# A change to a kernel

A Trainium2 kernel in Tile for eight cores. Each change is traced through the code before it is run; then its result is given, and at the end why.

## The inputs

From the reference program:

~~~python
kernel_name = 'mk_adj_preln_d2_adj_r2_c84d4b'
_drawn_inputs = setup_float32
def setup_float32(seed: int=0):
    np.random.seed(seed)
    _w = jnp.asarray
    def _rec_inputs():
        import jax
        import jax.numpy as jnp
        _gk = jax.random.key(0)
        x = -9.806e-05 + 1 * jax.random.normal(jax.random.fold_in(_gk, 1), (4096, 128), jnp.float32)
        _a = jax.random.bernoulli(jax.random.fold_in(_gk, 2), 0.00390625, (4096, 4096))
        _a = jnp.logical_or(_a, jnp.swapaxes(_a, -1, -2))
        _a = jnp.logical_or(_a, jnp.eye(4096, dtype=bool))
        _af = _a.astype(jnp.float32)
        _af = _af * jax.random.uniform(jax.random.fold_in(_gk, 3), (4096, 4096), jnp.float32, 0.05, 1)
        adj = _af
        return (x, adj)
    x, adj = _rec_inputs()
    def _L0_gnn_setup():
        import jax, jax.numpy as jnp
        import numpy as np
        def _lap_mul(A, x):
            d = 1.0 / jnp.sqrt(jnp.sum(A, axis=-1))
            return d[:, None] * (A @ (d[:, None] * x))
        key = jax.random.key(0)
        k1, k2, k3, k4, k5, k6 = jax.random.split(key, 6)
        N, D_IN, D_OUT = (2048, 128, 128)
        x = jax.random.normal(k1, (N, D_IN), dtype=jnp.float32)
        A = jax.random.uniform(k2, (N, N), dtype=jnp.float32)
        s1 = 1.0 / np.sqrt(D_IN)
        W1 = jax.random.uniform(k3, (D_IN, D_OUT), minval=-s1, maxval=s1, dtype=jnp.float32)
        b1 = jax.random.uniform(k4, (D_OUT,), minval=-s1, maxval=s1, dtype=jnp.float32)
        W2 = jax.random.uniform(k5, (D_IN, D_OUT), minval=-s1, maxval=s1, dtype=jnp.float32)
        b2 = jax.random.uniform(k6, (D_OUT,), minval=-s1, maxval=s1, dtype=jnp.float32)
        return {'x': x, 'A': A, 'W1': W1, 'b1': b1, 'W2': W2, 'b2': b2, 'sigma': 1, 'k': 4}
    _L0_gnn_all = _L0_gnn_setup()
    _L0_gnn_in = {k: v for k, v in _L0_gnn_all.items() if k in ('W1', 'b1', 'W2', 'b2')}
    del _L0_gnn_all
    def _L1_gnn_setup():
        import jax, jax.numpy as jnp
        import numpy as np
        N = 8192
        F_IN = 128
        F_OUT = 128
        key = jax.random.key(0)
        k1, k2, k3, k4 = jax.random.split(key, 4)
        x = jax.random.normal(k1, (N, F_IN), dtype=jnp.float32)
        adj = jax.random.uniform(k2, (N, N), dtype=jnp.float32)
        bound = 1.0 / np.sqrt(2 * F_IN)
        W = jax.random.uniform(k3, (F_OUT, 2 * F_IN), minval=-bound, maxval=bound, dtype=jnp.float32)
        b = jax.random.uniform(k4, (F_OUT,), minval=-bound, maxval=bound, dtype=jnp.float32)
        return {'x': x, 'adj': adj, 'W': W, 'b': b}
    _L1_gnn_all = _L1_gnn_setup()
    _L1_gnn_in = {k: v for k, v in _L1_gnn_all.items() if k in ('W', 'b')}
    del _L1_gnn_all
    return {'x': x, 'adj': adj, 'L0_gnn_W1': _L0_gnn_in['W1'], 'L0_gnn_b1': _L0_gnn_in['b1'], 'L0_gnn_W2': _L0_gnn_in['W2'], 'L0_gnn_b2': _L0_gnn_in['b2'], 'L1_gnn_W': _L1_gnn_in['W'], 'L1_gnn_b': _L1_gnn_in['b']}
def setup_float32(seed=0):
    import zlib
    import numpy as np
    out = dict(_drawn_inputs(seed))
    spreads = {}
    factors = {'L0_gnn_W1': 5.883, 'L0_gnn_b1': 8.0, 'L1_gnn_b': 5.22}
    for name, (base, spread) in spreads.items():
        noise = np.random.default_rng([zlib.crc32(name.encode()), seed]).standard_normal(out[name].shape)
        drawn = base * np.exp(spread * noise) if base else spread * noise
        out[name] = jnp.asarray(drawn.astype(out[name].dtype))
    for name, factor in factors.items():
        out[name] = (out[name] * factor).astype(out[name].dtype)
    return out
def setup_inputs():
    return {k: jnp.asarray(v).astype(jnp.bfloat16) for k, v in setup_float32(0).items()}
~~~

## The kernel

This version passes the check below.

~~~python
from concourse import mybir, bass
bf = mybir.dt.bfloat16
f32 = mybir.dt.float32
u32 = mybir.dt.uint32
u16 = mybir.dt.uint16
i32 = mybir.dt.int32
AF = mybir.ActivationFunctionType
OP = mybir.AluOpType
AX = mybir.AxisListType
GRP = [list(range(8))]
def input_shard_spec():
    ax = ("core_a", "core_b", "hbm")
    return {"x": (ax, None), "adj": (ax, None)}
def kernel(tc, ins, outs):
    nc = tc.nc
    x, adj, W, b = ins["x"], ins["adj"], ins["L1_gnn_W"], ins["L1_gnn_b"]
    W1, b1, W2, b2 = ins["L0_gnn_W1"], ins["L0_gnn_b1"], ins["L0_gnn_W2"], ins["L0_gnn_b2"]
    out = outs[0]
    V, S_, P, E = nc.vector, nc.scalar, nc.gpsimd, nc.tensor
    nc.scalar.preload_act_table_set("natural_log_exp_and_others")
    u2d = nc.dram_tensor("u2d", [4096, 128], bf)
    with tc.sbuf_pool(name="sb", bufs=1) as sb, tc.sbuf_pool(name="pa", bufs=4) as pa_, tc.psum_pool(name="sc", bufs=3) as psc, \
            tc.psum_pool(name="bk", bufs=1) as pbk, tc.manual_schedule():
        T = lambda n, s, d=bf: sb.tile(list(s), d, name=n)
        R4 = range(4)
        PS = lambda s, d=f32: psc.tile(list(s), d, name="sc", tag="sc")
        BK = lambda i, s, d=f32: pbk.tile(list(s), d, name=f"bk{i}", tag=f"bk{i}")
        u1a = [T(f"u1a{t}", [128, 8, 128]) for t in R4]
        zTa = [T(f"zTa{h}", [128, 8, 256]) for h in range(2)]
        auga = [T(f"auga{h}", [128, 8, 128]) for h in range(2)]
        v2a = [T(f"v2a{t}", [128, 8, 130]) for t in R4]
        ga = [T(f"ga{t}", [128, 8, 128]) for t in R4]
        x2a = [T(f"x2a{h}", [128, 8, 2, 128]) for h in range(2)]
        u2v = u2d[:, :].rearrange("(r p t) f -> r p (t f)", p=128, t=4)
        shared = [u2v] + [a[:] for a in u1a + zTa + auga + v2a + ga + x2a]
        with tc.collective(replica_groups=GRP, shared_outs=shared, sems=19) as cc:
            sems = list(cc.sems)
            def send(dst, src, pat):
                r = sems.pop(0)
                inc = cc.remote_dma_broadcast_einops(dst, src, remote_sem=r, repeat=pat)
                cc.wait_inc(r, inc, acquire=[dst])
            xt = T("xt", [128, 4, 128])
            nc.sync.dma_start(out=xt[:], in_=x[:, :].rearrange("(p t) f -> p t f", t=4))
            w12 = T("w12", [128, 256])
            nc.scalar.dma_start(out=w12[:, 0:128], in_=W1[:, :])
            nc.scalar.dma_start(out=w12[:, 128:256], in_=W2[:, :])
            A = [[None, None] for _ in R4]
            av = adj[:, :].rearrange("(p t) (h j) -> t h p j", t=4, h=2)
            def load_a(t, hf):
                A[t][hf] = pa_.tile([128, 2048], bf, name="A", tag="A")
                nc.sync.dma_start(out=A[t][hf][:], in_=av[t, hf])
            bb3 = T("bb3", [128, 3, 128])
            for t, hf in ((0, 0), (0, 1), (1, 0), (1, 1)):
                load_a(t, hf)
            wl = T("wl", [128, 256])
            S_.dma_start(out=wl[:], in_=W[:, :])
            wm = T("wm", [128, 512])
            V.memset(wm[:], 0.0)
            epsc = T("epsc", [128, 1], f32)
            V.memset(epsc[:], 1e-5)
            epsd = T("epsd", [128, 1], f32)
            V.memset(epsd[:], 1e-10)
            u2 = T("u2", [128, 4, 130])
            V.memset(u2[:, :, 128:130], 1.0)
            sel = T("sel", [128, 2, 128])
            V.memset(sel[:], 0.0)
            for g in R4:
                V.memset(sel[32 * g:32 * g + 6, 1], -0.5)
            for g in R4:
                V.memset(sel[32 * g:32 * g + 3, 1], 0.0)
                V.memset(sel[32 * g:32 * g + 3, 0], -0.5)
            rep = [T(f"rep{h}", [128, 4, 32]) for h in range(2)]
            for h in range(2):
                V.memset(rep[h][:], 0.0)
            ident = T("ident", [128, 128])
            P.memset(ident[:], 0.0)
            P.affine_select(out=ident[:], in_=ident[:], compare_op=OP.not_equal, fill=1.0, base=0,
                            pattern=[[-1, 128]], channel_multiplier=1)
            it4 = T("it4", [128, 128, 4], u16)
            P.iota(it4[:], pattern=[[4, 128], [0, 4]], base=0, channel_multiplier=0, allow_small_or_imprecise_dtypes=True)
            itc = T("itc", [128, 4, 8], f32)
            P.iota(itc[:], pattern=[[1, 4], [512, 8]], base=0, channel_multiplier=0, allow_small_or_imprecise_dtypes=True)
            K = [[T(f"K{h}{i}", [128, 2048], i32) for i in range(2)] for h in range(2)]
            def iota_k(h, i):
                P.iota(K[h][i][:], pattern=[[512, 8], [1, 2], [4, 128]], base=2 * h, channel_multiplier=0)
            iota_k(0, 0)
            pwm = PS([128, 2, 512])
            for i in range(9):
                E.matmul(pwm[:, i % 2], lhsT=wm[:, 0:128], rhs=wm[:], start=True, stop=True)
            hc = T("hc", [128, 4, 128])
            hT = T("hT", [128, 4, 128])
            st = T("st", [128, 4, 6], f32)
            mv = T("mv", [128, 4, 2], f32)
            lnv = T("lnv", [128, 4], f32)
            rstd = T("rstd", [128, 4], f32)
            for t in R4:
                V.bn_stats(st[:, t], xt[:, t])
            for t in R4:
                V.bn_aggr(mv[:, t], st[:, t])
            for t in R4:
                V.tensor_scalar(hc[:, t], xt[:, t], mv[:, t, 0:1], 0.0, OP.subtract, OP.max)
            S_.activation(lnv[:], mv[:, :, 1], AF.Ln, bias=epsc[:], scale=1.0)
            S_.activation(rstd[:], lnv[:], AF.Exp, scale=-0.5)
            S_.mul(lnv[:], lnv[:], -0.5)
            AT = [[T(f"AT{t}{hf}", [128, 16, 128]) for hf in range(2)] for t in R4]
            rsp = T("rsp", [128, 4, 2], f32)
            rs = T("rs", [128, 4], f32)
            lnr = T("lnr", [128, 4], f32)
            d = T("d", [128, 4], f32)
            dr = T("dr", [128, 4], f32)
            u12 = T("u12", [128, 4, 256])
            junk = T("junk", [128, 2048])
            u1s = [T(f"u1s{t}", [128, 128]) for t in R4]
            pz = [BK(i, [128, 2, 128]) for i in range(2)]
            started = set()
            def unit(acc, key, src, tp, t, last=False):
                for R in range(8):
                    E.matmul(acc, lhsT=AT[t][R // 4][:, (R % 4) * 4 + tp, :], rhs=src[tp][:, R, 0:128],
                             start=key not in started, stop=last and R == 7, skip_group_check=True)
                    started.add(key)
            def zunit(tp, t):
                unit(pz[t // 2][:, t % 2], ("z", t // 2), u1a, tp, t, last=tp == 3 and t % 2 == 1)
            def trans(t, hf, nv, mid=None, ucopy=False):
                a = A[t][hf]
                a4 = a[:].rearrange("p (r q t) -> p r t q", r=4, t=4)
                pt = PS([128, 16, 128], bf)
                for c in range(16):
                    if c == 8 and mid:
                        mid()
                    E.transpose(pt[:, c], a4[:, c // 4, c % 4], ident[:])
                V.tensor_scalar(junk[:], a[:], 1.0, 0.0, OP.mult, OP.add, accum_out=rsp[:, t, hf:hf + 1])
                if ucopy:
                    V.tensor_copy(u12[:, :, 0:128], pu[:, :, 0:128])
                if hf == 1:
                    S_.activation(lnr[:, t:t + 1], rsp[:, t, 0:1], AF.Ln, bias=rsp[:, t, 1:2], scale=1.0)
                    S_.activation(dr[:, t:t + 1], lnr[:, t:t + 1], AF.Exp, scale=-0.5, bias=lnv[:, t:t + 1])
                if ucopy:
                    S_.copy(u12[:, :, 128:256], pu[:, :, 128:256])
                if nv:
                    V.tensor_copy(AT[t][hf][:, 0:8], pt[:, 0:8])
                else:
                    S_.copy(AT[t][hf][:, 0:8], pt[:, 0:8])
                S_.copy(AT[t][hf][:, 8:16], pt[:, 8:16])
                if hf == 1:
                    P.tensor_scalar(u1s[t][:], u12[:, t, 0:128], dr[:, t:t + 1], None, OP.mult)
                    S_.activation(d[:, t:t + 1], lnr[:, t:t + 1], AF.Exp, scale=-0.5)
                    send(u1a[t][:], u1s[t][:], "R p f -> S p R f")
            iota_k(0, 1)
            iota_k(1, 0)
            pu = PS([128, 4, 256])
            ph = PS([128, 4, 128], bf)
            for t in R4:
                E.transpose(ph[:, t], hc[:, t], ident[:])
            S_.copy(hT[:], ph[:])
            def umm():
                for t in R4:
                    E.matmul(pu[:, t], lhsT=hT[:, t], rhs=w12[:], start=True, stop=True)
            trans(0, 0, 0, mid=umm)
            load_a(2, 0)
            trans(0, 1, 1, ucopy=True)
            load_a(2, 1)
            iota_k(1, 1)
            trans(1, 0, 1)
            load_a(3, 0)
            trans(1, 1, 1)
            load_a(3, 1)
            for i, v in enumerate((b1, b2, b)):
                nc.sync.dma_start(out=bb3[:, i], in_=v[:].partition_broadcast(128))
            trans(2, 0, 0)
            trans(2, 1, 1)
            zunit(0, 0)
            trans(3, 0, 1)
            zunit(0, 1)
            trans(3, 1, 1)
            zunit(1, 0)
            zunit(1, 1)
            for t in R4:
                V.tensor_scalar(u2[:, t, 0:128], u12[:, t, 128:256], rstd[:, t:t + 1], None, OP.mult)
            send(u2v, u2[:, :, 0:128], "R p t f -> S R p (t f)")
            wlT = T("wlT", [128, 2, 128])
            pw = PS([128, 2, 128], bf)
            for t in range(2):
                E.transpose(pw[:, t], wl[:, t * 128:(t + 1) * 128], ident[:])
            S_.copy(wlT[:], pw[:])
            for tp, t in ((0, 2), (1, 2), (2, 0), (2, 1)):
                zunit(tp, t)
            V.tensor_tensor(out=rs[:], in0=rsp[:, :, 0], in1=rsp[:, :, 1], op=OP.add)
            b1f = T("b1f", [128, 128], f32)
            V.tensor_copy(b1f[:], bb3[:, 0])
            xb2 = T("xb2", [128, 4, 128], f32)
            P.tensor_tensor(out=xb2[:], in0=xt[:], in1=bb3[:, 1].unsqueeze(1).to_broadcast([128, 4, 128]), op=OP.add)
            zTs = [T(f"zTs{h}", [128, 256]) for h in range(2)]
            nsq = T("nsq", [128, 4], f32)
            zz = [T(f"z{h}", [128, 2, 128]) for h in range(2)]
            q3 = [T(f"q3{h}", [128, 2, 3], f32) for h in range(2)]
            def zpost_a(h):
                y = T(f"y{h}", [128, 2, 128], f32)
                z, q = zz[h], q3[h]
                for i in range(2):
                    t = 2 * h + i
                    V.scalar_tensor_tensor(out=y[:, i], in0=pz[h][:, i], scalar=d[:, t:t + 1], in1=b1f[:], op0=OP.mult, op1=OP.add)
                V.scalar_tensor_tensor(out=z[:], in0=y[:], scalar=0.1, in1=y[:], op0=OP.mult, op1=OP.max)
                zj = T(f"zj{h}", [128, 2, 128], f32)
                S_.activation(zj[:, 0], z[:, 0], AF.Square, accum_out=q[:, 0, 0:1])
                V.scalar_tensor_tensor(out=zj[:, 1], in0=z[:, 1], scalar=1.0, in1=z[:, 1], op0=OP.mult, op1=OP.mult, accum_out=q[:, 1, 0:1])
            def zpost_b(h):
                z, q = zz[h], q3[h]
                pzt = PS([128, 2, 128], bf)
                for i in range(2):
                    E.transpose(pzt[:, i], z[:, i], ident[:])
                S_.copy(zTs[h][:], pzt[:].rearrange("p a b -> p (a b)"))
                send(zTa[h][:], zTs[h][:], "R p f -> S p R f")
            def zpost_c(h):
                q = q3[h]
                qh = q[:].rearrange("p a k -> p (a k)").bitcast(bf).rearrange("p (a k two) -> p a k two", k=3, two=2)[:, :, :, 1]
                for i in range(2):
                    V.tensor_tensor(out=q[:, :, i + 1], in0=q[:, :, i], in1=qh[:, :, i], op=OP.subtract)
                V.tensor_copy(rep[h][:, :, 0:6].rearrange("p g (a k) -> p g a k", k=3), qh.unsqueeze(1).to_broadcast([128, 4, 2, 3]))
                pa = PS([128, 128], bf)
                E.transpose(pa[:], rep[h][:].rearrange("p a b -> p (a b)"), ident[:])
                aug = T(f"aug{h}", [128, 128])
                V.tensor_copy(aug[:], pa[:])
                V.tensor_scalar(nsq[:, 2 * h:2 * h + 2], q[:, :, 0], -0.5 - 2.0 ** -23, None, OP.mult)
                send(auga[h][:], aug[:], "R p f -> S p R f")
            zunit(3, 0)
            zunit(3, 1)
            zpost_a(0)
            for tp, t in ((2, 2), (0, 3), (1, 3)):
                zunit(tp, t)
            zpost_b(0)
            zpost_c(0)
            for tp, t in ((2, 3), (3, 2), (3, 3)):
                zunit(tp, t)
            zpost_a(1)
            m16 = T("m16", [128, 4, 3, 8], f32)
            m8 = T("m8", [128, 4, 8], f32)
            S = T("S", [128, 4, 4], f32)
            ssum = T("ssum", [128, 4], f32)
            d2 = T("d2", [128, 4], f32)
            idx = T("idx", [128, 4, 4], u32)
            G = [T(f"G{t}", [128, 4, 128]) for t in R4]
            v2s = [T(f"v2s{t}", [128, 130]) for t in R4]
            mvv = m8[:].rearrange("p t k -> p (t k)").bitcast(bf).rearrange("p (t k two) -> p t k two", t=4, two=2)
            muv = m8[:].rearrange("p t k -> p (t k)").bitcast(u16).rearrange("p (t k two) -> p t k two", t=4, two=2)
            pm = None
            def scores(h, t, mid, between=None):
                kb = K[h][t % 2]
                kv = kb[:].bitcast(bf).rearrange("p (j two) -> p j two", two=2)
                zl = zTs[t // 2][:, (t % 2) * 128:(t % 2 + 1) * 128]
                ps = [PS([128, 2, 512]) for _ in range(2)]
                for q in range(2):
                    for r in range(2):
                        R = q * 4 + r * 2
                        E.matmul(ps[q][:, r], lhsT=zl, rhs=zTa[h][:, R:R + 2], start=True, stop=False, skip_group_check=True)
                if between:
                    between()
                for tt in range(2):
                    for j in range(4):
                        pv = ps[j // 2][:, j % 2].rearrange("p (a t q) -> p a t q", a=2, t=2)
                        E.matmul(pv[:, :, tt], lhsT=sel[32 * j:32 * j + 32, tt], rhs=auga[h][32 * j:32 * j + 32, 2 * j:2 * j + 2],
                                 start=False, stop=tt == 1, skip_group_check=True, tile_position=(32 * j, 0))
                for q in range(2):
                    S_.activation(kv[:, q * 1024:(q + 1) * 1024, 1], ps[q][:].rearrange("p a b -> p (a b)"),
                                  AF.Identity, bias=nsq[:, t:t + 1], scale=1.0)
                    if mid is not None:
                        chain(mid, q)
            def topk(h, t):
                kb = K[h][t % 2][:].bitcast(f32)
                if h == 0 and t == 0:
                    V.max(out=m16[:, t, 0], in_=kb[:, 0:1024])
                    V.max(out=m16[:, t, 2], in_=kb[:, 1024:2048])
                else:
                    V.max(out=m16[:, t, h], in_=kb)
            def merge(t):
                V.max(out=m8[:, t], in_=m16[:, t, 0:3 if t == 0 else 2].rearrange("p a b -> p (a b)"))
                V.tensor_scalar(S[:, t], mvv[:, t, 0:4, 1], -2.0, 0.0, OP.mult, OP.max)
                V.tensor_copy(idx[:, t], muv[:, t, 0:4, 0])
            def chain(t, q):
                if q == 0:
                    S_.activation(S[:, t], S[:, t], AF.Ln, bias=epsd[:], scale=1.0)
                    S_.activation(S[:, t], S[:, t], AF.Exp, scale=0.5)
                    S_.activation(S[:, t], S[:, t], AF.Exp, scale=-0.5, accum_out=ssum[:, t:t + 1])
                else:
                    S_.activation(d2[:, t:t + 1], ssum[:, t:t + 1], AF.Ln, bias=rs[:, t:t + 1], scale=1.0)
                    S_.activation(d2[:, t:t + 1], d2[:, t:t + 1], AF.Exp, scale=-0.5)
            def v2send(t):
                V.tensor_scalar(v2s[t][:], u2[:, t], d2[:, t:t + 1], None, OP.mult)
                send(v2a[t][:], v2s[t][:], "R p f -> S p R f")
            def gath(t, ks):
                for k in ks:
                    P.indirect_dma_start(out=G[t][:, k], out_offset=None, in_=u2d[:, :],
                                         in_offset=bass.IndirectOffsetOnAxis(ap=idx[:, t, k:k + 1], axis=0))
            def munit(tp):
                for t in R4:
                    unit(pm[t // 2][:, t % 2], ("m", t // 2), v2a, tp, t)
            jp = T("jp", [128, 4, 4], u16)
            jc = T("jc", [128, 4, 4], u32)
            jcf = T("jcf", [128, 4, 4], f32)
            msk = T("msk", [128, 16, 32], f32)
            OH = [T(f"OH{t}", [128, 128, 4]) for t in R4]
            OHT = [T(f"OHT{t}", [128, 4, 128]) for t in R4]
            fl = lambda a: a[:].rearrange("p a b -> p (a b)")
            def onehot(t):
                V.tensor_scalar(jp[:, t], muv[:, t, 0:4, 0], 508, None, OP.bitwise_and)
                V.tensor_tensor(out=OH[t][:], in0=it4[:], in1=jp[:, t].unsqueeze(1).to_broadcast([128, 128, 4]), op=OP.is_equal)
            def oht(t, eng):
                po = PS([128, 4, 128], bf)
                for k in R4:
                    E.transpose(po[:, k], OH[t][:, :, k], ident[:])
                eng(OHT[t][:], po[:])
            def v2sendp(t):
                P.tensor_scalar(v2s[t][:], u2[:, t], d2[:, t:t + 1], None, OP.mult)
                send(v2a[t][:], v2s[t][:], "R p f -> S p R f")
            def warm(n):
                for _ in range(n):
                    E.matmul(wps[:], lhsT=wm[:, 0:128], rhs=wm[:], start=True, stop=True)
            scores(0, 0, None, between=lambda: zpost_b(1))
            zpost_c(1)
            wps = BK(1, [128, 512])
            scores(0, 1, None)
            topk(0, 0)
            warm(1)
            scores(1, 0, None)
            topk(0, 1)
            warm(1)
            scores(1, 1, None)
            topk(1, 0)
            merge(0)
            gath(0, R4)
            warm(1)
            scores(0, 2, None)
            topk(1, 1)
            merge(1)
            warm(1)
            scores(1, 2, 0)
            v2sendp(0)
            gath(1, R4)
            topk(0, 2)
            onehot(0)
            warm(1)
            scores(0, 3, 1)
            v2sendp(1)
            topk(1, 2)
            merge(2)
            gath(2, (0, 1))
            onehot(1)
            warm(1)
            scores(1, 3, 2)
            v2sendp(2)
            gath(2, (2, 3))
            topk(0, 3)
            onehot(2)
            warm(2)
            pm = [BK(i, [128, 2, 128]) for i in range(2)]
            munit(0)
            oht(0, S_.copy)
            munit(1)
            oht(1, S_.copy)
            topk(1, 3)
            merge(3)
            chain(3, 0)
            chain(3, 1)
            oht(2, S_.copy)
            munit(2)
            onehot(3)
            gath(3, (0,))
            V.tensor_scalar(jc[:], idx[:], 3 + 512 * 7, None, OP.bitwise_and)
            V.tensor_copy(jcf[:], jc[:])
            v2send(3)
            gath(3, (1, 2, 3))
            oht(3, V.tensor_copy)
            V.tensor_tensor(out=msk[:], in0=itc[:].rearrange("p a b -> p (a b)").unsqueeze(1).to_broadcast([128, 16, 32]),
                            in1=fl(jcf).unsqueeze(2).to_broadcast([128, 16, 32]), op=OP.is_equal)
            pl = [PS([128, 2, 8, 32]) for _ in range(2)]
            pl3 = PS([128, 16, 8])
            def lookup(dst, t, tp, first, last):
                for k in R4:
                    E.matmul(dst(k), lhsT=OHT[t][:, k], rhs=v2a[tp][:, :, 128],
                             start=first and k == 0, stop=last and k == 3, skip_group_check=True)
            dm = T("dm", [128, 16, 24], f32)
            dm3 = T("dm3", [128, 16, 8], f32)
            dn = T("dn", [128, 16], f32)
            dn3 = T("dn3", [128, 16], f32)
            wt = T("wt", [128, 16], f32)
            mk = lambda t, a, b: msk[:, 4 * t:4 * t + 4, a:b]
            for t in R4:
                q = pl[t // 2][:, t % 2]
                for tp in range(3):
                    lookup(lambda k: q[:, k, tp * 8:(tp + 1) * 8], t, tp, tp == 0, tp == 2)
                V.tensor_tensor(out=dm[:, 4 * t:4 * t + 4], in0=q[:, 0:4, 0:24], in1=mk(t, 0, 24), op=OP.mult)
            V.tensor_reduce(out=dn[:], in_=dm[:], axis=AX.X, op=OP.add)
            for t in R4:
                lookup(lambda k: pl3[:, t * 4 + k], t, 3, t == 0, t == 3)
            for t in R4:
                unit(pm[t // 2][:, t % 2], ("m", t // 2), v2a, 3, t)
            V.tensor_tensor(out=dm3[:], in0=pl3[:], in1=msk[:, :, 24:32], op=OP.mult)
            V.tensor_reduce(out=dn3[:], in_=dm3[:], axis=AX.X, op=OP.add)
            V.tensor_tensor(out=dn[:], in0=dn[:], in1=dn3[:], op=OP.add)
            V.tensor_tensor(out=wt[:], in0=dn[:], in1=fl(S), op=OP.mult)
            dg = [T(f"dg{t}", [128, 4, 128]) for t in R4]
            for t in R4:
                for k in R4:
                    if k < 3 - t % 2:
                        V.tensor_scalar(dg[t][:, k], ident[:], wt[:, t * 4 + k:t * 4 + k + 1], None, OP.mult)
                    else:
                        S_.mul(dg[t][:, k], ident[:], wt[:, t * 4 + k:t * 4 + k + 1])
                for k in R4:
                    E.matmul(pm[t // 2][:, t % 2], lhsT=dg[t][:, k], rhs=G[t][:, k], start=False, stop=t % 2 == 1 and k == 3, skip_group_check=True)
            x1 = T("x1", [128, 4, 128], f32)
            xbb = T("xbb", [128, 4, 128], f32)
            h2 = T("h2", [128, 4, 128])
            s = T("s", [128, 4, 128], f32)
            hT2 = T("hT2", [128, 4, 128])
            g = [T(f"g{t}", [128, 128]) for t in R4]
            st2 = T("st2", [128, 4, 6], f32)
            mv2 = T("mv2", [128, 4, 2], f32)
            r2 = T("r2", [128, 4], f32)
            pu2 = []
            def sterm(t):
                V.scalar_tensor_tensor(out=s[:, t], in0=pu2[t // 2][:, 1, t % 2 * 256:t % 2 * 256 + 128], scalar=r2[:, t:t + 1], in1=xbb[:, t], op0=OP.mult, op1=OP.add)
            po = PS([128, 2, 512])
            def ln_a(t):
                V.scalar_tensor_tensor(out=x1[:, t], in0=pm[t // 2][:, t % 2], scalar=d2[:, t:t + 1], in1=xb2[:, t], op0=OP.mult, op1=OP.add)
                V.bn_stats(st2[:, t], x1[:, t])
                V.bn_aggr(mv2[:, t], st2[:, t])
                V.tensor_scalar(h2[:, t], x1[:, t], mv2[:, t, 0:1], 0.0, OP.subtract, OP.max)
                if t % 2 == 0:
                    pu2.append(PS([128, 2, 512]))
                pht = pu2[-1][:, 0, t % 2 * 64:t % 2 * 64 + 64].bitcast(bf)
                E.transpose(pht, h2[:, t], ident[:])
                S_.activation(r2[:, t:t + 1], mv2[:, t, 1:2], AF.Ln, bias=epsc[:], scale=1.0)
                S_.activation(r2[:, t:t + 1], r2[:, t:t + 1], AF.Exp, scale=-0.5)
                S_.copy(hT2[:, t], pht)
            def ln_b(t):
                ptu = pu2[t // 2][:, 1, t % 2 * 256:t % 2 * 256 + 256]
                E.matmul(ptu, lhsT=hT2[:, t], rhs=fl(wlT), start=t % 2 == 0, stop=t % 2 == 1, skip_group_check=True)
                S_.mul(g[t][:], ptu[:, 128:256], r2[:, t:t + 1])
                send(ga[t][:], g[t][:], "R p f -> S p R f")
                P.tensor_tensor(out=xbb[:, t], in0=x1[:, t], in1=bb3[:, 2], op=OP.add)
            def warm2(n):
                for _ in range(n):
                    E.matmul(po[:, 1], lhsT=wm[:, 0:128], rhs=wm[:], start=True, stop=True)
            warm2(2)
            ln_a(0)
            warm2(2)
            ln_b(0)
            ln_a(1)
            warm2(2)
            ln_b(1)
            ln_a(2)
            warm2(2)
            ln_b(2)
            ln_a(3)
            warm2(1)
            ln_b(3)
            for t in R4:
                sterm(t)
            ov = out[:, :].rearrange("(r p h t) f -> h p r (t f)", p=128, h=2, t=2)
            x2 = [T(f"x2{h}", [128, 2, 128]) for h in range(2)]
            def gunit(tp, t):
                unit(po[:, t // 2, t % 2 * 128:t % 2 * 128 + 128], ("o", t // 2), ga, tp, t, last=tp == 3 and t % 2 == 1)
            for tp in range(2):
                for t in R4:
                    gunit(tp, t)
            for h in range(2):
                for tp in (2, 3):
                    for t in (2 * h, 2 * h + 1):
                        gunit(tp, t)
                V.tensor_tensor(out=x2[h][:], in0=po[:, h, 0:256].rearrange("p (a b) -> p a b", a=2), in1=s[:, 2 * h:2 * h + 2], op=OP.add)
                send(x2a[h][:].rearrange("p r t f -> p r (t f)"), x2[h][:].rearrange("p t f -> p (t f)"), "R p f -> S p R f")
                nc.sync.dma_start(out=ov[h], in_=x2a[h][:].rearrange("p r t f -> p r (t f)"))
~~~

## The check

Each version is built for the chip and then run in the instruction-level simulator with its race detector on. The run must end, and the outputs must be finite and agree with the reference within bounds. A version can fail by a data race, a semaphore race, a deadlock, NaN or inf, wrong values, a read of memory that it has not written, or a refusal by the build. The simulator fills memory that was never written with NaN and refuses most reads of bytes that still belong to an earlier tile. Tile gives a tile its slot at its first write; tiles of one tag take their slots in the order in which the code first writes them, while other ready work may be reordered; a deadlock over slots is found when the kernel is built. The race detector takes semaphore waits and drains, with what follows from them, as order. Queue order serves between TensorE's matmuls and transposes, except in the row-tile case below; on another engine it does not order a compute instruction's write after an earlier compute instruction's read, whatever the distance. It also counts as data races, when nothing orders them, two engines on one PSUM bank and 32-partition quadrant, reads included; two matmuls from different row tiles of one tiling mode into one bank and quadrant; and two Pool instructions in which different Q7 cores both read or both write the same 16 partitions, the cores being counted from each operand's start partition. A wait on an engine's compute instruction covers its earlier compute instructions. Most reads of SBUF or PSUM bytes last written under another tensor's name are refused, padding included.

## Change 1, to the kernel above

~~~diff
--- before.py
+++ after.py
@@ -19,39 +19,43 @@
     V, S_, P, E = nc.vector, nc.scalar, nc.gpsimd, nc.tensor
     nc.scalar.preload_act_table_set("natural_log_exp_and_others")
     u2d = nc.dram_tensor("u2d", [4096, 128], bf)
-    with tc.sbuf_pool(name="sb", bufs=1) as sb, tc.sbuf_pool(name="pa", bufs=4) as pa_, tc.psum_pool(name="sc", bufs=3) as psc, \
+    with tc.sbuf_pool(name="sb", bufs=1) as sb, tc.psum_pool(name="sc", bufs=3) as psc, \
             tc.psum_pool(name="bk", bufs=1) as pbk, tc.manual_schedule():
         T = lambda n, s, d=bf: sb.tile(list(s), d, name=n)
         R4 = range(4)
         PS = lambda s, d=f32: psc.tile(list(s), d, name="sc", tag="sc")
         BK = lambda i, s, d=f32: pbk.tile(list(s), d, name=f"bk{i}", tag=f"bk{i}")
         u1a = [T(f"u1a{t}", [128, 8, 128]) for t in R4]
-        zTa = [T(f"zTa{h}", [128, 8, 256]) for h in range(2)]
-        auga = [T(f"auga{h}", [128, 8, 128]) for h in range(2)]
+        zTa = [T(f"zTa{t}", [128, 8, 128]) for t in R4]
+        repa = [T(f"repa{t}", [128, 8, 16]) for t in R4]
         v2a = [T(f"v2a{t}", [128, 8, 130]) for t in R4]
         ga = [T(f"ga{t}", [128, 8, 128]) for t in R4]
         x2a = [T(f"x2a{h}", [128, 8, 2, 128]) for h in range(2)]
         u2v = u2d[:, :].rearrange("(r p t) f -> r p (t f)", p=128, t=4)
-        shared = [u2v] + [a[:] for a in u1a + zTa + auga + v2a + ga + x2a]
-        with tc.collective(replica_groups=GRP, shared_outs=shared, sems=19) as cc:
+        shared = [u2v] + [a[:] for a in u1a + zTa + repa + v2a + ga + x2a]
+        with tc.collective(replica_groups=GRP, shared_outs=shared, sems=23) as cc:
             sems = list(cc.sems)
             def send(dst, src, pat):
                 r = sems.pop(0)
                 inc = cc.remote_dma_broadcast_einops(dst, src, remote_sem=r, repeat=pat)
                 cc.wait_inc(r, inc, acquire=[dst])
             xt = T("xt", [128, 4, 128])
-            nc.sync.dma_start(out=xt[:], in_=x[:, :].rearrange("(p t) f -> p t f", t=4))
+            S_.dma_start(out=xt[:], in_=x[:, :].rearrange("(p t) f -> p t f", t=4))
             w12 = T("w12", [128, 256])
-            nc.scalar.dma_start(out=w12[:, 0:128], in_=W1[:, :])
-            nc.scalar.dma_start(out=w12[:, 128:256], in_=W2[:, :])
-            A = [[None, None] for _ in R4]
+            S_.dma_start(out=w12[:, 0:128], in_=W1[:, :])
+            S_.dma_start(out=w12[:, 128:256], in_=W2[:, :])
+            A = [[T(f"A{t}{hf}", [128, 2048]) for hf in range(2)] for t in R4]
             av = adj[:, :].rearrange("(p t) (h j) -> t h p j", t=4, h=2)
-            def load_a(t, hf):
-                A[t][hf] = pa_.tile([128, 2048], bf, name="A", tag="A")
-                nc.sync.dma_start(out=A[t][hf][:], in_=av[t, hf])
+            scr = T("scr", [1, 16])
+            def load_a(i):
+                if i >= 3:
+                    nc.sync.dma_start(out=scr[0:1, 2 * i:2 * i + 2], in_=A[(i - 3) // 2][(i - 3) % 2][0:1, 0:2])
+                nc.sync.dma_start(out=A[i // 2][i % 2][:], in_=av[i // 2, i % 2])
             bb3 = T("bb3", [128, 3, 128])
-            for t, hf in ((0, 0), (0, 1), (1, 0), (1, 1)):
-                load_a(t, hf)
+            for i in range(8):
+                load_a(i)
+            for i, v in enumerate((b1, b2, b)):
+                nc.sync.dma_start(out=bb3[:, i], in_=v[:].partition_broadcast(128))
             wl = T("wl", [128, 256])
             S_.dma_start(out=wl[:], in_=W[:, :])
             wm = T("wm", [128, 512])
@@ -65,13 +69,13 @@
             sel = T("sel", [128, 2, 128])
             V.memset(sel[:], 0.0)
             for g in R4:
-                V.memset(sel[32 * g:32 * g + 6, 1], -0.5)
+                V.memset(sel[32 * g:32 * g + 3, 0], -0.5)
+                V.memset(sel[32 * g:32 * g + 19, 1], -0.5)
             for g in R4:
-                V.memset(sel[32 * g:32 * g + 3, 1], 0.0)
-                V.memset(sel[32 * g:32 * g + 3, 0], -0.5)
-            rep = [T(f"rep{h}", [128, 4, 32]) for h in range(2)]
-            for h in range(2):
-                V.memset(rep[h][:], 0.0)
+                V.memset(sel[32 * g:32 * g + 16, 1], 0.0)
+            qs = [T(f"qs{t}", [128, 16]) for t in R4]
+            for t in R4:
+                V.memset(qs[t][:], 0.0)
             ident = T("ident", [128, 128])
             P.memset(ident[:], 0.0)
             P.affine_select(out=ident[:], in_=ident[:], compare_op=OP.not_equal, fill=1.0, base=0,
@@ -82,7 +86,7 @@
             P.iota(itc[:], pattern=[[1, 4], [512, 8]], base=0, channel_multiplier=0, allow_small_or_imprecise_dtypes=True)
             K = [[T(f"K{h}{i}", [128, 2048], i32) for i in range(2)] for h in range(2)]
             def iota_k(h, i):
-                P.iota(K[h][i][:], pattern=[[512, 8], [1, 2], [4, 128]], base=2 * h, channel_multiplier=0)
+                P.iota(K[h][i][:], pattern=[[1, 2], [512, 8], [4, 128]], base=2 * h, channel_multiplier=0)
             iota_k(0, 0)
             pwm = PS([128, 2, 512])
             for i in range(9):
@@ -105,6 +109,8 @@
             AT = [[T(f"AT{t}{hf}", [128, 16, 128]) for hf in range(2)] for t in R4]
             rsp = T("rsp", [128, 4, 2], f32)
             rs = T("rs", [128, 4], f32)
+            rsc = T("rsc", [128, 1], f32)
+            junk2 = T("junk2", [128, 768])
             lnr = T("lnr", [128, 4], f32)
             d = T("d", [128, 4], f32)
             dr = T("dr", [128, 4], f32)
@@ -119,7 +125,7 @@
                              start=key not in started, stop=last and R == 7, skip_group_check=True)
                     started.add(key)
             def zunit(tp, t):
-                unit(pz[t // 2][:, t % 2], ("z", t // 2), u1a, tp, t, last=tp == 3 and t % 2 == 1)
+                unit(pz[t % 2][:, t // 2], ("z", t % 2), u1a, tp, t, last=tp == 3)
             def trans(t, hf, nv, mid=None, ucopy=False):
                 a = A[t][hf]
                 a4 = a[:].rearrange("p (r q t) -> p r t q", r=4, t=4)
@@ -128,11 +134,16 @@
                     if c == 8 and mid:
                         mid()
                     E.transpose(pt[:, c], a4[:, c // 4, c % 4], ident[:])
-                V.tensor_scalar(junk[:], a[:], 1.0, 0.0, OP.mult, OP.add, accum_out=rsp[:, t, hf:hf + 1])
+                fin = (t, hf) == (3, 1)
+                w = 1280 if fin else 2048
+                V.tensor_scalar(junk[:, 0:w], a[:, 0:w], 1.0, 0.0, OP.mult, OP.add, accum_out=rsp[:, t, hf:hf + 1])
+                if fin:
+                    V.tensor_tensor(out=rsp[:, 3, 0:1], in0=rsp[:, 3, 0:1], in1=rsp[:, 3, 1:2], op=OP.add)
+                    S_.activation(junk2[:], a[:, w:2048], AF.Copy, accum_out=rsc[:])
                 if ucopy:
                     V.tensor_copy(u12[:, :, 0:128], pu[:, :, 0:128])
                 if hf == 1:
-                    S_.activation(lnr[:, t:t + 1], rsp[:, t, 0:1], AF.Ln, bias=rsp[:, t, 1:2], scale=1.0)
+                    S_.activation(lnr[:, t:t + 1], rsc[:] if fin else rsp[:, t, 1:2], AF.Ln, bias=rsp[:, t, 0:1], scale=1.0)
                     S_.activation(dr[:, t:t + 1], lnr[:, t:t + 1], AF.Exp, scale=-0.5, bias=lnv[:, t:t + 1])
                 if ucopy:
                     S_.copy(u12[:, :, 128:256], pu[:, :, 128:256])
@@ -142,7 +153,7 @@
                     S_.copy(AT[t][hf][:, 0:8], pt[:, 0:8])
                 S_.copy(AT[t][hf][:, 8:16], pt[:, 8:16])
                 if hf == 1:
-                    P.tensor_scalar(u1s[t][:], u12[:, t, 0:128], dr[:, t:t + 1], None, OP.mult)
+                    (V if fin else P).tensor_scalar(u1s[t][:], u12[:, t, 0:128], dr[:, t:t + 1], None, OP.mult)
                     S_.activation(d[:, t:t + 1], lnr[:, t:t + 1], AF.Exp, scale=-0.5)
                     send(u1a[t][:], u1s[t][:], "R p f -> S p R f")
             iota_k(0, 1)
@@ -156,82 +167,69 @@
                 for t in R4:
                     E.matmul(pu[:, t], lhsT=hT[:, t], rhs=w12[:], start=True, stop=True)
             trans(0, 0, 0, mid=umm)
-            load_a(2, 0)
             trans(0, 1, 1, ucopy=True)
-            load_a(2, 1)
             iota_k(1, 1)
             trans(1, 0, 1)
-            load_a(3, 0)
             trans(1, 1, 1)
-            load_a(3, 1)
-            for i, v in enumerate((b1, b2, b)):
-                nc.sync.dma_start(out=bb3[:, i], in_=v[:].partition_broadcast(128))
             trans(2, 0, 0)
             trans(2, 1, 1)
             zunit(0, 0)
+            zunit(0, 1)
             trans(3, 0, 1)
-            zunit(0, 1)
+            zunit(0, 2)
+            zunit(1, 0)
             trans(3, 1, 1)
-            zunit(1, 0)
-            zunit(1, 1)
-            for t in R4:
-                V.tensor_scalar(u2[:, t, 0:128], u12[:, t, 128:256], rstd[:, t:t + 1], None, OP.mult)
-            send(u2v, u2[:, :, 0:128], "R p t f -> S R p (t f)")
-            wlT = T("wlT", [128, 2, 128])
-            pw = PS([128, 2, 128], bf)
-            for t in range(2):
-                E.transpose(pw[:, t], wl[:, t * 128:(t + 1) * 128], ident[:])
-            S_.copy(wlT[:], pw[:])
-            for tp, t in ((0, 2), (1, 2), (2, 0), (2, 1)):
+            for tp, t in ((1, 1), (1, 2), (2, 0), (2, 1), (0, 3)):
                 zunit(tp, t)
-            V.tensor_tensor(out=rs[:], in0=rsp[:, :, 0], in1=rsp[:, :, 1], op=OP.add)
+            P.tensor_tensor(out=rs[:, 0:3], in0=rsp[:, 0:3, 0], in1=rsp[:, 0:3, 1], op=OP.add)
+            P.tensor_tensor(out=rs[:, 3:4], in0=rsp[:, 3, 0:1], in1=rsc[:], op=OP.add)
             b1f = T("b1f", [128, 128], f32)
             V.tensor_copy(b1f[:], bb3[:, 0])
-            xb2 = T("xb2", [128, 4, 128], f32)
-            P.tensor_tensor(out=xb2[:], in0=xt[:], in1=bb3[:, 1].unsqueeze(1).to_broadcast([128, 4, 128]), op=OP.add)
-            zTs = [T(f"zTs{h}", [128, 256]) for h in range(2)]
+            zTs = [T(f"zTs{t}", [128, 128]) for t in R4]
+            augT = [T(f"augT{t}", [128, 128]) for t in R4]
             nsq = T("nsq", [128, 4], f32)
-            zz = [T(f"z{h}", [128, 2, 128]) for h in range(2)]
-            q3 = [T(f"q3{h}", [128, 2, 3], f32) for h in range(2)]
-            def zpost_a(h):
-                y = T(f"y{h}", [128, 2, 128], f32)
-                z, q = zz[h], q3[h]
+            zz = [T(f"z{t}", [128, 128]) for t in R4]
+            q3 = [T(f"q3{t}", [128, 3], f32) for t in R4]
+            def post_a(t):
+                y = T(f"y{t}", [128, 128], f32)
+                V.scalar_tensor_tensor(out=y[:], in0=pz[t % 2][:, t // 2], scalar=d[:, t:t + 1], in1=b1f[:], op0=OP.mult, op1=OP.add)
+                V.scalar_tensor_tensor(out=zz[t][:], in0=y[:], scalar=0.1, in1=y[:], op0=OP.mult, op1=OP.max)
+            def post_b(t):
+                pzt = PS([128, 128], bf)
+                E.transpose(pzt[:], zz[t][:], ident[:])
+                S_.copy(zTs[t][:], pzt[:])
+                zj = T(f"zj{t}", [128, 128], f32)
+                S_.activation(zj[:], zz[t][:], AF.Square, accum_out=q3[t][:, 0:1])
+                send(zTa[t][:], zTs[t][:], "R p f -> S p R f")
+            def post_c(t):
+                q = q3[t]
+                qh = q[:].bitcast(bf).rearrange("p (k two) -> p k two", two=2)[:, :, 1]
                 for i in range(2):
-                    t = 2 * h + i
-                    V.scalar_tensor_tensor(out=y[:, i], in0=pz[h][:, i], scalar=d[:, t:t + 1], in1=b1f[:], op0=OP.mult, op1=OP.add)
-                V.scalar_tensor_tensor(out=z[:], in0=y[:], scalar=0.1, in1=y[:], op0=OP.mult, op1=OP.max)
-                zj = T(f"zj{h}", [128, 2, 128], f32)
-                S_.activation(zj[:, 0], z[:, 0], AF.Square, accum_out=q[:, 0, 0:1])
-                V.scalar_tensor_tensor(out=zj[:, 1], in0=z[:, 1], scalar=1.0, in1=z[:, 1], op0=OP.mult, op1=OP.mult, accum_out=q[:, 1, 0:1])
-            def zpost_b(h):
-                z, q = zz[h], q3[h]
-                pzt = PS([128, 2, 128], bf)
-                for i in range(2):
-                    E.transpose(pzt[:, i], z[:, i], ident[:])
-                S_.copy(zTs[h][:], pzt[:].rearrange("p a b -> p (a b)"))
-                send(zTa[h][:], zTs[h][:], "R p f -> S p R f")
-            def zpost_c(h):
-                q = q3[h]
-                qh = q[:].rearrange("p a k -> p (a k)").bitcast(bf).rearrange("p (a k two) -> p a k two", k=3, two=2)[:, :, :, 1]
-                for i in range(2):
-                    V.tensor_tensor(out=q[:, :, i + 1], in0=q[:, :, i], in1=qh[:, :, i], op=OP.subtract)
-                V.tensor_copy(rep[h][:, :, 0:6].rearrange("p g (a k) -> p g a k", k=3), qh.unsqueeze(1).to_broadcast([128, 4, 2, 3]))
+                    V.tensor_tensor(out=q[:, i + 1:i + 2], in0=q[:, i:i + 1], in1=qh[:, i:i + 1], op=OP.subtract)
+                V.tensor_copy(qs[t][:, 0:3], qh)
+                V.tensor_scalar(nsq[:, t:t + 1], q[:, 0:1], -0.5 - 2.0 ** -23, None, OP.mult)
+                send(repa[t][:], qs[t][:], "R p f -> S p R f")
+            def trq(tp):
                 pa = PS([128, 128], bf)
-                E.transpose(pa[:], rep[h][:].rearrange("p a b -> p (a b)"), ident[:])
-                aug = T(f"aug{h}", [128, 128])
-                V.tensor_copy(aug[:], pa[:])
-                V.tensor_scalar(nsq[:, 2 * h:2 * h + 2], q[:, :, 0], -0.5 - 2.0 ** -23, None, OP.mult)
-                send(auga[h][:], aug[:], "R p f -> S p R f")
+                E.transpose(pa[:], repa[tp][:].rearrange("p a b -> p (a b)"), ident[:])
+                if tp < 2:
+                    V.tensor_copy(augT[tp][:], pa[:])
+                else:
+                    S_.copy(augT[tp][:], pa[:])
             zunit(3, 0)
+            post_a(0)
             zunit(3, 1)
-            zpost_a(0)
-            for tp, t in ((2, 2), (0, 3), (1, 3)):
-                zunit(tp, t)
-            zpost_b(0)
-            zpost_c(0)
-            for tp, t in ((2, 3), (3, 2), (3, 3)):
-                zunit(tp, t)
-            zpost_a(1)
+            post_a(1)
+            post_b(0)
+            post_c(0)
+            zunit(2, 2)
+            zunit(3, 2)
+            post_a(2)
+            post_b(1)
+            post_c(1)
+            zunit(1, 3)
+            post_b(2)
+            post_c(2)
             m16 = T("m16", [128, 4, 3, 8], f32)
             m8 = T("m8", [128, 4, 8], f32)
             S = T("S", [128, 4, 4], f32)
@@ -243,36 +241,26 @@
             mvv = m8[:].rearrange("p t k -> p (t k)").bitcast(bf).rearrange("p (t k two) -> p t k two", t=4, two=2)
             muv = m8[:].rearrange("p t k -> p (t k)").bitcast(u16).rearrange("p (t k two) -> p t k two", t=4, two=2)
             pm = None
-            def scores(h, t, mid, between=None):
-                kb = K[h][t % 2]
-                kv = kb[:].bitcast(bf).rearrange("p (j two) -> p j two", two=2)
-                zl = zTs[t // 2][:, (t % 2) * 128:(t % 2 + 1) * 128]
-                ps = [PS([128, 2, 512]) for _ in range(2)]
+            def scores(tp, t, between=None):
+                kv = K[tp // 2][t % 2][:].bitcast(bf).rearrange("p (j two) -> p j two", two=2)
+                ps = PS([128, 2, 512])
                 for q in range(2):
-                    for r in range(2):
-                        R = q * 4 + r * 2
-                        E.matmul(ps[q][:, r], lhsT=zl, rhs=zTa[h][:, R:R + 2], start=True, stop=False, skip_group_check=True)
+                    E.matmul(ps[:, q], lhsT=zTs[t][:], rhs=zTa[tp][:, 4 * q:4 * q + 4], start=True, stop=False, skip_group_check=True)
                 if between:
                     between()
-                for tt in range(2):
-                    for j in range(4):
-                        pv = ps[j // 2][:, j % 2].rearrange("p (a t q) -> p a t q", a=2, t=2)
-                        E.matmul(pv[:, :, tt], lhsT=sel[32 * j:32 * j + 32, tt], rhs=auga[h][32 * j:32 * j + 32, 2 * j:2 * j + 2],
-                                 start=False, stop=tt == 1, skip_group_check=True, tile_position=(32 * j, 0))
-                for q in range(2):
-                    S_.activation(kv[:, q * 1024:(q + 1) * 1024, 1], ps[q][:].rearrange("p a b -> p (a b)"),
-                                  AF.Identity, bias=nsq[:, t:t + 1], scale=1.0)
-                    if mid is not None:
-                        chain(mid, q)
-            def topk(h, t):
-                kb = K[h][t % 2][:].bitcast(f32)
-                if h == 0 and t == 0:
-                    V.max(out=m16[:, t, 0], in_=kb[:, 0:1024])
-                    V.max(out=m16[:, t, 2], in_=kb[:, 1024:2048])
-                else:
-                    V.max(out=m16[:, t, h], in_=kb)
+                for r in range(2):
+                    for g in R4:
+                        c = (2 * g + r) % 4
+                        E.matmul(ps[:, g // 2, c * 128:(c + 1) * 128], lhsT=sel[32 * g:32 * g + 32, r], rhs=augT[tp][32 * g:32 * g + 32],
+                                 start=False, stop=True, skip_group_check=True, tile_position=(32 * g, 0))
+                o = tp % 2 * 1024
+                S_.activation(kv[:, o:o + 1024, 1], ps[:].rearrange("p a b -> p (a b)"), AF.Identity, bias=nsq[:, t:t + 1], scale=1.0)
+            def topk(t, a, n, slot):
+                kb = K[a // 2][t % 2][:].bitcast(f32)
+                o = a % 2 * 1024
+                V.max(out=m16[:, t, slot], in_=kb[:, o:o + n * 1024])
             def merge(t):
-                V.max(out=m8[:, t], in_=m16[:, t, 0:3 if t == 0 else 2].rearrange("p a b -> p (a b)"))
+                V.max(out=m8[:, t], in_=m16[:, t, 0:3 if t < 2 else 2].rearrange("p a b -> p (a b)"))
                 V.tensor_scalar(S[:, t], mvv[:, t, 0:4, 1], -2.0, 0.0, OP.mult, OP.max)
                 V.tensor_copy(idx[:, t], muv[:, t, 0:4, 0])
             def chain(t, q):
@@ -314,52 +302,81 @@
             def warm(n):
                 for _ in range(n):
                     E.matmul(wps[:], lhsT=wm[:, 0:128], rhs=wm[:], start=True, stop=True)
-            scores(0, 0, None, between=lambda: zpost_b(1))
-            zpost_c(1)
+            scores(0, 0, between=lambda: trq(0))
+            scores(0, 1)
+            topk(0, 0, 1, 0)
+            zunit(2, 3)
+            zunit(3, 3)
+            topk(1, 0, 1, 0)
+            post_a(3)
+            scores(1, 0, between=lambda: trq(1))
+            post_b(3)
+            post_c(3)
+            for t in R4:
+                P.tensor_scalar(u2[:, t, 0:128], u12[:, t, 128:256], rstd[:, t:t + 1], None, OP.mult)
+            send(u2v, u2[:, :, 0:128], "R p t f -> S R p (t f)")
+            xb2 = T("xb2", [128, 4, 128], f32)
+            P.tensor_tensor(out=xb2[:], in0=xt[:], in1=bb3[:, 1].unsqueeze(1).to_broadcast([128, 4, 128]), op=OP.add)
             wps = BK(1, [128, 512])
-            scores(0, 1, None)
-            topk(0, 0)
-            warm(1)
-            scores(1, 0, None)
-            topk(0, 1)
-            warm(1)
-            scores(1, 1, None)
-            topk(1, 0)
+            scores(1, 1)
+            topk(0, 1, 1, 1)
+            scores(0, 2)
+            topk(1, 1, 1, 1)
+            warm(1)
+            scores(1, 2)
+            topk(2, 0, 2, 0)
+            scores(2, 0, between=lambda: trq(2))
+            warm(1)
+            scores(3, 0, between=lambda: trq(3))
+            topk(0, 2, 2, 2)
             merge(0)
             gath(0, R4)
-            warm(1)
-            scores(0, 2, None)
-            topk(1, 1)
+            scores(2, 1)
+            warm(1)
+            scores(3, 1)
+            topk(1, 2, 2, 2)
             merge(1)
-            warm(1)
-            scores(1, 2, 0)
+            gath(1, R4)
+            wlT = T("wlT", [128, 2, 128])
+            pw = PS([128, 2, 128], bf)
+            for t in range(2):
+                E.transpose(pw[:, t], wl[:, t * 128:(t + 1) * 128], ident[:])
+            S_.copy(wlT[:], pw[:])
+            scores(2, 2)
+            warm(1)
+            scores(3, 2)
+            topk(2, 2, 2, 1)
+            merge(2)
+            onehot(0)
+            scores(0, 3)
+            chain(0, 0)
+            chain(0, 1)
+            warm(1)
+            scores(1, 3)
+            chain(1, 0)
+            chain(1, 1)
             v2sendp(0)
-            gath(1, R4)
-            topk(0, 2)
-            onehot(0)
-            warm(1)
-            scores(0, 3, 1)
             v2sendp(1)
-            topk(1, 2)
-            merge(2)
-            gath(2, (0, 1))
+            topk(3, 0, 2, 0)
             onehot(1)
-            warm(1)
-            scores(1, 3, 2)
+            scores(2, 3)
+            warm(1)
+            chain(2, 0)
+            chain(2, 1)
+            scores(3, 3)
             v2sendp(2)
-            gath(2, (2, 3))
-            topk(0, 3)
-            onehot(2)
+            gath(2, R4)
+            topk(3, 2, 2, 1)
             warm(2)
             pm = [BK(i, [128, 2, 128]) for i in range(2)]
+            oht(0, S_.copy)
             munit(0)
-            oht(0, S_.copy)
+            oht(1, S_.copy)
             munit(1)
-            oht(1, S_.copy)
-            topk(1, 3)
             merge(3)
             chain(3, 0)
             chain(3, 1)
+            onehot(2)
             oht(2, S_.copy)
             munit(2)
             onehot(3)
~~~

### Trace

1. Hunks in diff order.
- Pools: `pa` is dropped; `zTa` becomes four [128,8,128], `auga` becomes `repa` (four [128,8,16]), and sems go from 19 to 23.
- Loads: x, W1 and W2 go on the ScalarE queue. `A` becomes eight own tiles, with a paced `load_a(i)` through `scr`, and the `bb3` loads come earlier.
- `sel` rows change, and `rep` becomes `qs`.
- `iota_k` pattern is reordered.
- `zunit` uses banks `pz[t % 2]`.
- `trans` splits the last row sum between VectorE and ScalarE (`rsc`, `junk2`).
- The z part becomes `post_a/b/c` and `trq` per tile.
- `scores(tp, t)` uses one two-bank `sc` tile; `topk` gets new ranges.
- The driver order is rewritten; `wlT`, `u2` and `xb2` move later.

2. Semaphores. Sends: `u1a` 4, `u2v` 1, `zTa` 4, `repa` 4, `v2a` 4, `ga` 4, `x2a` 2. The total is 23, and `sems=23` matches. Each `pop(0)` takes its own semaphore, so no wait can be met by another send's increments.

3. SBUF space. The largest rows are: shared arrays 42112 bytes, `A` 32768, `K` 32768, `AT` 32768. `junk`, `junk2`, `u12` and `u1s` are 8704; the z tiles with `b1f` and `xb2` are about 9700; `G`, `OH`, `OHT` and `dg` are 16384; the final stage is about 10200; the rest is about 15500 plus padding. The sum is near 201 to 203 thousand bytes. The Trainium skill's page "SBUF — State Buffer" leaves about 208 KiB (212992). The margin is near 10 KiB, so space holds.

4. Paced loads. For i = 0..2 the load goes out at once. At i = 3, `scr[0:1, 6:8]` is filled from `A[0][0]`; i = 4 reads `A[0][1]`; i = 7 reads `A[2][0]` into `scr[0:1, 14:16]`. `scr` is 16 wide, so the index fits. Does anything circle? Each small copy needs a load issued three earlier on the same queue, and that load needs nothing later. The source was written under its own name `A{t}{hf}`. Closed.

5. Row sums. At (3,1), w = 1280 and the tail is 768, which is the size of `junk2`. `rsp[:,3,0]` gains `rsp[:,3,1]`, then `rsc` supplies the tail. `lnr` takes `rsc` with bias `rsp[:,3,0:1]`, and `rs[:,3:4]` adds `rsc` as well. For other t, input and bias are merely exchanged. All accumulators are fp32. Closed.

6. z accumulation. The sixteen (tp, t) pairs: before `post_a(0)` come all tp for t = 0; `(3,1)` precedes `post_a(1)`; `(2,2)` and `(3,2)` precede `post_a(2)`; `(0,3)`, `(1,3)`, `(2,3)`, `(3,3)` precede `post_a(3)`. Each appears once. Bank `pz[0]` holds t = 0 and 2; the first matmul of key ("z",0) alone has start, so t = 2 finds cleared bits and overwrites. Does `post_a(0)` collide with `zunit(2,2)` in that bank? Both touch one tile, and Tile serializes a same-bank pair of two engines within a tensor. Closed. `wps` takes bk1 after `post_a(3)`, its last reader.

7. Norm data. `qs[t][:, 0:3]` holds three bf16 parts; the other columns are zero by `V.memset(qs[t][:], 0.0)`. After `trq`, rank R occupies partitions 16R to 16R+15 of `augT`. With R = 2g + r, that is 32g + 16r. `sel` column block 0 holds -0.5 on rows 0–2 of each group; block 1 holds -0.5 on rows 0–18 and then 0 on rows 0–15, leaving rows 16–18. The values and the target column `c = (2 * g + r) % 4` in bank `g // 2` agree with rank R. Arithmetic is right.

8. Pool slots. Tag `sc` has three slots of two banks, with bk0 and bk1 taking the other two. In `scores(0,0)` the slots needed are `ps` and, inside `between`, `pa`; `pa` is released by the copy to `augT`, which does not wait on `ps`. `post_b` uses one slot, read by ScalarE. `pu` is released after `trans(0,1)`. No tile waits on a tile written after it. `pw` moves, but is read by `S_.copy(wlT[:], pw[:])` at once. Closed.

9. Now the matmuls in `scores`, where the bank mapping changes. Removed: `ps[j // 2][:, j % 2]`, where j = 0, 1, 2, 3 went to four different banks, one per row tile. Added: `ps[:, g // 2, c * 128:(c + 1) * 128]` with `tile_position=(32 * g, 0)`. By hand for r = 0: g = 0 gives row tile 0, bank 0, c = 0; g = 1 gives row tile 32, bank 0, c = 2; g = 2 gives row tile 64, bank 1, c = 0; g = 3 gives row tile 96, bank 1, c = 2. For r = 1: g = 0 to bank 0, c = 1; g = 1 to bank 0, c = 3; and so on.

10. Question: is anything between the g = 0 and g = 1 matmuls that orders them? They are adjacent in the TensorE queue. Both depend on `augT[tp]`, and that wait is met before g = 0; no further wait follows before g = 1. `lhsT` is 128 columns wide, so each writes all four quadrants of the bank. They are of one tiling mode (32 rows by 128 columns) and of different row tiles. The columns are disjoint, but the Trainium skill's page "PSUM — Partial Sum Buffer" states that different row tiles cannot access one bank at the same time, that software must order them, and that such writes into one bank and quadrant raise the collision. Tile gives two TensorE instructions queue order only, and across row tiles that is not enough. The check names this pair as a data race. The suspicion stands: it is met in the first `scores(0, 0)` and in all sixteen calls.

11. Could the K = 128 matmuls before it matter? They are another tiling mode, so they are not the named case; the g = 0 and g = 1 pair suffices.

12. Remaining places. K reuse: `scores(0, 2)` writes `K[0][0]` after `topk(0, 1, 1, 1)`; `scores(2, 2)` follows `topk(0, 2, 2, 2)`; `scores(0, 3)` follows `topk(1, 1, 1, 1)`; `scores(2, 3)` follows `topk(1, 2, 2, 2)`. The iota pattern [1,2],[512,8],[4,128] with base 2h gives row 512R + 4p + tp, which matches the layout. `m16` slots: t = 0 and 1 fill 0, 1, 2; t = 2 and 3 fill 0 and 1, as `merge` reads. `chain`, `v2send` and `gath` occur for each t once. No other fault appears.

13. Weighing. Nothing found stops the build: space, semaphores, slots and operand forms hold. Values would be right if the TensorE writes landed in order. The pair in step 10 is unordered on every schedule, because nothing stands between the adjacent matmuls, and it comes at the first scores call. The forecast is a data race on a PSUM bank shared by two row tiles.

Verdict before the run: it fails with a data race (chance of passing: 5 in 100).

### Result

The version failed with a data race.

~~~text
concourse.bass_interp.WorkerRaceCondition: Worker process crashed during simulation: 1 (exit code 1), 4 (exit code 1), 7 (exit code 1), 8 (exit code 1)
Worker 1 raised bass_rust.PsumBankConflict: PSUM bank conflict (core 0): PE WRITE(sc_671) and the earlier PE WRITE(sc_671) both use PSUM bank 2, partitions 0-31, and nothing orders them: the earlier instruction is PE instruction #528 and engine PE is only synchronized with PE instructions through #526. PSUM collision: two Tensor Engine matmuls from different row tiles (stationary operands at SBUF partitions 0 and 32, tiling mode 32x128) write the same PSUM bank quadrant (partitions 0-127 and 0-127) without ordering. The PE array runs different row tiles of one tiling mode concurrently; on trn2 [cut]
Prior Instruction I-677 :  PE Matmult wait:S[DVE_88]>=70 out=[dt.float32@sc_671_set:[[1024, 128], [1, 128]]] in=[dt.bfloat16@augT0_544_set:[[128, 32], [1, 128]], dt.bfloat16@sel_172_set:[[256, 32], [1, 128]]] start_tensor_calc=False stop_tensor_calc=True tile_size=(32, 128) tile_position=(0, 0) ldweights=False  layer=timed_kernel
Current Instruction I-678 :  PE Matmult out=[dt.float32@sc_671_set+256:[[1024, 128], [1, 128]]] in=[dt.bfloat16@augT0_544_set+4096:[[128, 32], [1, 128]], dt.bfloat16@sel_172_set+8192:[[256, 32], [1, 128]]] start_tensor_calc=False stop_tensor_calc=True tile_size=(32, 128) tile_position=(32, 0) ldweights=False  layer=timed_kernel
Prior Instruction Traceback:
File "kernel.py", line 305, in kernel
scores(0, 0, between=lambda: trq(0))
File "kernel.py", line 254, in scores
E.matmul(ps[:, g // 2, c * 128:(c + 1) * 128], lhsT=sel[32 * g:32 * g + 32, r], rhs=augT[tp][32 * g:32 * g + 32],
~~~

## Trying a fix

Step 10 found this pair: instructions I-677 and I-678 in `scores(0, 0)` write `sc_671`, bank 2, from row tiles 0 and 32, mode 32x128, with PE ordered only through #526. Four row tiles share two banks; selectors spanning all 128 rows remove row tiling in every call.

~~~diff
--- before.py
+++ after.py
@@ -67,11 +67,11 @@
             u2 = T("u2", [128, 4, 130])
             V.memset(u2[:, :, 128:130], 1.0)
-            sel = T("sel", [128, 2, 128])
+            sel = T("sel", [128, 8, 128])
             V.memset(sel[:], 0.0)
             for g in R4:
-                V.memset(sel[32 * g:32 * g + 3, 0], -0.5)
-                V.memset(sel[32 * g:32 * g + 19, 1], -0.5)
+                V.memset(sel[32 * g:32 * g + 3, 2 * g], -0.5)
+                V.memset(sel[32 * g:32 * g + 19, 2 * g + 1], -0.5)
             for g in R4:
-                V.memset(sel[32 * g:32 * g + 16, 1], 0.0)
+                V.memset(sel[32 * g:32 * g + 16, 2 * g + 1], 0.0)
             qs = [T(f"qs{t}", [128, 16]) for t in R4]
             for t in R4:
@@ -252,6 +252,6 @@
                     for g in R4:
                         c = (2 * g + r) % 4
-                        E.matmul(ps[:, g // 2, c * 128:(c + 1) * 128], lhsT=sel[32 * g:32 * g + 32, r], rhs=augT[tp][32 * g:32 * g + 32],
-                                 start=False, stop=True, skip_group_check=True, tile_position=(32 * g, 0))
+                        E.matmul(ps[:, g // 2, c * 128:(c + 1) * 128], lhsT=sel[:, 2 * g + r], rhs=augT[tp][:],
+                                 start=False, stop=True, skip_group_check=True)
                 o = tp % 2 * 1024
                 S_.activation(kv[:, o:o + 1024, 1], ps[:].rearrange("p a b -> p (a b)"), AF.Identity, bias=nsq[:, t:t + 1], scale=1.0)
~~~

Each matmul now uses all 128 rows, so no two row tiles meet and queue order suffices. Selector 2g + r keeps -0.5 only on its rank's three rows; the other rows of `augT` are finite and meet zeros, so the sums stay. `sel` grows by 1536 bytes per partition, inside the margin near 10 KiB that step 3 counts. A fault later in the rewritten order could still show, since the first run stopped early. Chance of passing: 87 in 100.

The patched version passed the check.

The pass confirms that the patch cures the fault: each matmul spans all 128 rows, so queue order serves, and the simulated values stayed within bounds, though the patched version was not run on a chip. It gives up the independent row tiles that could run side by side, and 1536 bytes per partition. Every other printed matmul and transpose takes operands that span all 128 partitions, so no second place needs mending.

## Why change 1 failed

The rule is that queue order does not serve between matmuls from different row tiles of one tiling mode that write one PSUM bank and quadrant, and that disjoint columns do not help. The Trainium skill's page on PSUM asks software to order such writes to one bank. Before change 1 the lines were protected by `ps[j // 2][:, j % 2]`: four row tiles, four banks.

A chip would be harmed: that page measured error 1004 at four or more fp32 columns per matmul, and these have 128.

The trace in hindsight. The forecast before the run of change 1 was right, and steps 9 and 10 decided it.

Step 8 holds: an `sc` tile beyond the third waits for an earlier tile's release, never for a tile written after it, and the build found no deadlock over slots. Step 3's total adds rounded parts; the run reached simulation, so the build found space, and the patched version fits with its larger `sel` too. Step 13's "on every schedule" rests on the code, in which nothing stands between the two matmuls; one run shows one order.

The failing run stopped in `scores(0, 0)` and compared no outputs. The patched version differs only in `sel` and in that loop's matmul operands. It keeps the rows that hold -0.5 for each rank and the target columns, so its pass bears out steps 4 to 7 and 12, except that "once" in step 12 is not a count of calls: `chain` is called twice for each t, once for each q, and `gath` twice for t = 3, with each k taken once.

To carry over. When matmuls use different row tiles, list the bank and quadrants that each writes and check that no two row tiles of one tiling mode share a bank and quadrant without a wait for the earlier matmul or an explicit drain between them.
